# AdaLN transformer block: soft-capped causal attention and two-expert routed feed-forward

A Trainium2 kernel in raw Bass, and a series of changes to it. Each change is traced through the code, then its result is given.

The kernel works through eight units, one per batch and half-sequence, in phases of 16 or 32 attention slots; the two middle batches run in a `Fori` loop. In each slot the tensor engine issues `qk` for the next slot and a trailing `pv` into `o_ps`, the scalar engine forms the capped exponentials in the ring `probs`, and GpSimd masks the diagonal blocks. `PLAN` fills the slots with items, most of them for other units: normalization and projections for later ones, and the output projection, routing, expert steps and gathers for earlier ones. Items that need PSUM alternate between the two halves of `bank`, ordered by `s_bank_full` and `s_bank_free`. The vector engine orders its own dependent operations through `s_chain`, and every DMA stream has a counting semaphore.

## The inputs

The reference program's inputs, by name, type and shape:

~~~text
L0_attn_x: float32 [4, 1024, 128]
L0_attn_Wq: float32 [128, 128]
L0_attn_Wk: float32 [32, 128]
L0_attn_Wv: float32 [32, 128]
L0_attn_Wo: float32 [128, 128]
L0_attn_q_norm_w: float32 [8]
L0_attn_k_norm_w: float32 [8]
L0_ffn_W1: float32 [8, 128, 512]
L0_ffn_b1: float32 [8, 512]
L0_ffn_W2: float32 [8, 512, 128]
L0_ffn_b2: float32 [8, 128]
L0_c: float32 [4, 128]
L0_wmod: float32 [128, 768]
~~~

## The kernel

This version passes the check below. Parts that the changes do not touch are left out, as marked.

~~~python
from contextlib import ExitStack
import numpy as np
import concourse.bass as bass
from concourse import mybir
ALU = mybir.AluOpType
ACT = mybir.ActivationFunctionType
F32 = mybir.dt.float32
BF16 = mybir.dt.bfloat16
I32 = mybir.dt.int32
AX = mybir.AxisListType
P = 128
NB, SEQ, D = 4, 1024, 128
NH, NKV, HD = 16, 4, 8
REP = NH // NKV
NQK = NH + NKV
NE, DFF = 8, 512
NC = DFF // P
QB = 512
TU = QB // P
TB = SEQ // P
NPIECE = 3
KR = NPIECE * NPIECE * HD
CAP = 30.0
SCALE = float(HD) ** -0.5
LN_EPS, RMS_EPS = 1e-5, 1e-6
QKVW = (NH + 2 * NKV) * HD
VW = 32
RING = 4
LAG = 2
KB_OF = (TU, 2 * TU)
SLOTS_OF = (NKV * KB_OF[0], NKV * KB_OF[1])
SLOTS = sum(SLOTS_OF)
assert SLOTS % RING == 0 and SLOTS_OF[0] % RING == 0
SETUP_USES = 1 + NB
PREP = ["stat", "root", "xn", "lnT", "qkv0", "qkv1", "square", "rms", "rroot", "heads", "spin_q", "spin_k",
        "qT", "qT2", "kT", "kT2"]
WITH_BANK = {"lnT", "qkv0", "qkv1", "qT", "kT", "turn", "oT", "wo", "rank", "hsT", "ffn", "w8", "b2"}
STEPS = (2 * QB + NE * (P - 1)) // P
QUARTERS = -(-STEPS // TU)
WROW = 2 * DFF + NC
WRING = 4
LEAD = 2
NOW = 7
def prep_items(back):
    return [(what, 0, back) for what in PREP]
CHAIN = ["oT", "wo", "stat2", "root2", "xn2", "pick", "pick2", "rank", "place", "steps"]
def slot_shape(qb, l):
    kv, kb = divmod(l, KB_OF[qb])
    d = kb - TU * qb
    return kv, kb, max(d, 0) * P, d >= 0
def quarter_steps(q):
    return min(TU, STEPS - TU * q)
def experts(steps, following):
    out = []
    ahead = steps + following
    for j, (u, back) in enumerate(steps):
        items = []
        if u == 0 and j == 0:
            items.append(("hsT", 0, back))
        if u == STEPS - 1 and j + 1 < len(steps):
            items.append(("hsT", 0, steps[j + 1][1]))
        if (u + 1) % TU == 0 and u + 1 < STEPS:
            items.append(("hsT", (u + 1) // TU, back))
        items.append(("ffn", u, back))
        if j + LEAD < len(ahead):
            items.append(("weights", *ahead[j + LEAD]))
        if u == STEPS - 1:
            items.append(("end", 0, back))
        out.append(items)
    return out
EARLY = [(u, 2) for u in range(NOW, STEPS)]
LATE = [(u, 2) for u in range(STEPS)] + [(u, 1) for u in range(NOW)]
LATEST = [(u, back) for back in (2, 1) for u in range(STEPS)]
FIRST = [(u, 1) for u in range(NOW)]
TAIL = [(u, 1) for u in range(STEPS)]
def shift(steps):
    return [(u, back - 1) for u, back in steps[:LEAD]]
def plan(kind, qb):
    nkb, n = KB_OF[qb], SLOTS_OF[qb]
    at = [[] for _ in range(n)]
    def put(slot, *items):
        at[min(slot, n - 1)] += items
    def along(count, first, last):
        long = [QB - slot_shape(qb, l)[2] for l in range(first, last)]
        ends = np.cumsum(long)
        return [first + int(np.searchsorted(ends, (j + 0.5) * ends[-1] / count)) for j in range(count)]
    for k in range(NKV - 1):
        put((k + 1) * nkb + LAG, ("turn", k, 0))
    if (kind, qb) == ("first", 0):
        for slot, item in zip(along(len(PREP), 0, 12), prep_items(-1)):
            put(slot, item)
        put(13, ("stacks", 0, -1), ("v", 0, -1))
        return at
    if qb == 0:
        put(0, ("stacks", 0, -1))
        put(8, ("v", 0, -1))
    elif kind != "last":
        for back, first, last in ((-1, 2, 15), (-2, 15, 30)):
            for slot, item in zip(along(len(PREP), first, last), prep_items(back)):
                put(slot, item)
        put(18, ("stacks", 0, -1))
        put(30, ("v", 0, -1))
    put(LAG, ("turn", NKV - 1, 1))
    for what, slot in zip(CHAIN, (3, 3, 4, 5, 6, 7, 7, 8, 9, 9) if qb else (3, 3, 4, 5, 6, 7, 7, 8, 9, 9)):
        put(slot, (what, 0, 1))
    for t in range(TU):
        put(10 + t, ("scatter", t, 1))
    put(14, ("sorted", 0, 1))
    if qb and kind != "first":
        for t in range(TU):
            put(t, ("gather", t, 3))
        put(2, ("w8", 0, 3))
        put(6, ("b2", 0, 3))
    following = shift(EARLY)
    if kind == "first":
        steps, first, last = FIRST, 18, n
        put(12, ("weights", 0, 1), ("weights", 1, 1))
    elif qb == 0:
        steps, first, last = EARLY, 0, n
        following = shift(LATE)
    elif kind == "mid":
        steps, first, last = LATE, 0, n
    else:
        steps, first, last = LATEST, 0, n
        following = []
    for slot, items in zip(along(len(steps), first, last), experts(steps, following)):
        put(slot, *items)
        if qb and items[-1][0] == "end" and items[-1][2] == 2:
            for t in range(TU):
                put(slot + 2 + t, ("gather", t, 2))
            put(slot + 8, ("w8", 0, 2), ("b2", 0, 2))
    return at
PLAN = {
    (kind, qb): plan(kind, qb) for kind in ("first", "mid", "last") for qb in range(2)
}
def tail():
    out = [("turn", NKV - 1, 1)]
    out += [("gather", t, 2) for t in range(TU)]
    out += [(what, 0, 1) for what in CHAIN]
    out += [("weights", u, 1) for u in range(LEAD)]
    out += [("scatter", t, 1) for t in range(TU)]
    out += [("sorted", 0, 1), ("w8", 0, 2), ("b2", 0, 2)]
    for items in experts(TAIL, []):
        out += items
    out += [("gather", t, 1) for t in range(TU)] + [("w8", 0, 1), ("b2", 0, 1)]
    return out
PLAN_TAIL = tail()
for phase_of in (("first", 1), ("mid", 1)):
    banked = [i for slot in PLAN[phase_of] for i in slot if i[0] in WITH_BANK]
    assert banked[-1] == ("ffn", NOW - 1, 1)
def uses(items):
    return sum(i[0] in WITH_BANK for i in items)
def uses_of(p):
    return sum(uses(s) for s in p)
USES_SETUP = SETUP_USES + uses(prep_items(0))
USES = {kind: uses_of(PLAN[kind, 0]) + uses_of(PLAN[kind, 1]) for kind in ("first", "mid", "last")}
assert USES["mid"] % 2 == 0
def use_base(kind, qb, i):
    if kind == "setup":
        return 0
    base = USES_SETUP + (uses_of(PLAN[kind, 0]) if qb == 1 else 0)
    if kind == "mid":
        base += USES["first"] + i * USES["mid"]
    if kind in ("last", "tail"):
        base += USES["first"] + (NB - 2) * USES["mid"] + (USES["last"] if kind == "tail" else 0)
    return base
def slot_base(b, qb):
    return b * SLOTS + qb * SLOTS_OF[0]
def diagonals(qb, l):
    return sum(slot_shape(qb, i)[3] for i in range(l))
def unit_of(b, qb, back):
    half = (qb - back) % 2
    return b - (back - qb + half) // 2, half, 2 * b + qb - back
def spread(ap, axis, n):
    shape = list(ap.shape)
    assert shape[axis] == 1
    shape[axis] = n
    return ap.broadcast_to(tuple(shape))
def wait(eng, sem, value):
    if isinstance(value, int) and value <= 0:
        return
    eng.wait_ge(sem, value)
CHAIN_LOOP = 178
def adaln_block(nc, x, wqkv, wo, q_w, k_w, weights, b2, c, wmod, rope, out, chain_counts):
    ctx = ExitStack()
    with ctx:
        def sb(name, shape, dt=F32):
            return ctx.enter_context(nc.sbuf_tensor(name, shape, dt))
        def ps(name, shape, dt=F32):
            return ctx.enter_context(nc.psum_tensor(name, shape, dt))
        def sem(name):
            return ctx.enter_context(nc.semaphore(name))
# ... lines 193 to 207 left out
        Q = [sb(f"q_stack{i}", [KR, NH, QB], BF16) for i in range(2)]
        K = [sb(f"k_stack{i}", [KR, i + 1, NKV, QB], BF16) for i in range(2)]
        V = [sb(f"v_pad{i}", [P, KB_OF[i], NKV, VW]) for i in range(2)]
# ... lines 211 to 274 left out
        q_dram = nc.dram_tensor("q_dram", (NB, 2, NPIECE, HD, NH, QB), BF16, kind="Internal").ap()
        k_dram = nc.dram_tensor("k_dram", (NB, 2, NPIECE, HD, NKV, QB), BF16, kind="Internal").ap()
        h_dram = [nc.dram_tensor(f"h_dram{i}", (STEPS * P, D), F32, kind="Internal").ap() for i in range(2)]
        y_dram = [nc.dram_tensor(f"y_dram{i}", (STEPS * P, D), F32, kind="Internal").ap() for i in range(2)]
# ... lines 279 to 319 left out
        def ds(i, n):
            return slice(i, i + n) if isinstance(i, int) else bass.ds(i, n)
        STORES = 2 * NPIECE
        LOADS = (NPIECE + 1, NPIECE + 2)
        CONSTS = 14
        block = ctx.enter_context(nc.Block())
        @block.sync
        def _(sp):
# ... lines 328 to 336 left out
            sp.dma_start(x_all[:, TU:, :], xt[:, TU:, :]).then_inc(s_x, 16)
            sp.dma_start(b2_sb[:, :], b2).then_inc(s_b2, 16)
            sp.wait_ge(s_zero, 1)
            for i in range(2):
                sp.dma_start(h_dram[i].rearrange("(s p) d -> p s d", p=P), spread(y_sb[:, 0, 0:1, :], 1, STEPS)) \
                    .then_inc(s_h_zero, 16)
            def store_pieces(b, half):
                sp.wait_ge(s_split, 2 * (2 * b + half) + 2)
                sp.sem_inc(s_alone, 1)
                for i in range(NPIECE):
                    for dst, src in ((k_dram, k_pieces), (q_dram, q_pieces)):
                        dst = dst[ds(b, 1), half, i, :, :, :].rearrange("a d h t -> h (a d) t")
                        sp.dma_start(dst, src[:, i, :]).then_inc(s_stored, 16)
            def load_stacks(b, qb):
                sp.wait_ge(s_stored, 16 * STORES * (2 * b + qb + 1))
                sp.sem_inc(s_alone, 1)
                wait(sp, s_scored, 2 * (slot_base(b, 0) if qb else slot_base(b, 0) - SLOTS_OF[1]))
                sp.sem_inc(s_alone, 1)
                for half in range(qb + 1):
                    src = k_dram[ds(b, 1), half, :, :, :, :].rearrange("a j d h t -> a (j d) (h t)")
                    sp.dma_start(K[qb][:, half, :, :], spread(src, 0, NPIECE)).then_inc(s_stack[qb], 16)
                for i in range(NPIECE):
                    src = q_dram[ds(b, 1), qb, i, :, :, :].rearrange("a d h t -> a d (h t)")
                    rows = slice(i * NPIECE * HD, (i + 1) * NPIECE * HD)
                    sp.dma_start(Q[qb][rows, :, :], spread(src, 0, NPIECE)).then_inc(s_stack[qb], 16)
            xo = out.rearrange("b (t p) d -> p (b t) d", p=P)
            def store_out(b, qb):
                sp.wait_ge(s_sum, 2 * b + qb + 2)
                sp.sem_inc(s_alone, 1)
                here = ds(b * TB + qb * TU, TU)
                sp.dma_start(xo[:, here, :], x_all[:, here, :]).then_inc(s_out, 16)
            def load_sorted(qb, unit):
                sp.wait_ge(s_scattered, 16 * 2 * TU * (unit + 1))
                sp.sem_inc(s_alone, 1)
                wait(sp, s_turned, QUARTERS * unit)
                sp.sem_inc(s_alone, 1)
                sp.dma_start(h_sorted[:, :, :], h_dram[qb].rearrange("(s p) d -> p s d", p=P)).then_inc(s_sorted, 16)
            def store_y(qb, unit, q):
                sp.wait_ge(s_y_free, QUARTERS * unit + q + 1)
                sp.sem_inc(s_alone, 1)
                if q == 0:
                    wait(sp, s_sum, unit)
                    sp.sem_inc(s_alone, 1)
                n = quarter_steps(q)
                rows = y_dram[qb][q * TU * P:(q * TU + n) * P, :]
                sp.dma_start(rows.rearrange("(s p) d -> p s d", p=P), y_sb[:, q % 2, 0:n, :]).then_inc(s_y_stored[q % 2], 16)
# ... lines 383 to 397 left out
            def phase(b, qb, kind):
                for slot in PLAN[kind, qb]:
                    for item in slot:
                        do(item, b, qb)
# ... lines 402 to 414 left out
        def _(pool):
            own = [0]
            def done(ins):
                own[0] += 1
                ins.then_inc(s_const, 1)
# ... lines 420 to 448 left out
            def pad_values(b, qb):
                pool.wait_ge(s_roped, 2 * b + qb + 1)
                wait(pool, s_pv, slot_base(b, 0) if qb else slot_base(b, 0) - SLOTS_OF[1])
                pool.sem_inc(s_alone, 1)
                src = qkv[:, 0:KB_OF[qb], NQK * HD:].rearrange("p t (k d) -> p t k d", d=HD)
                nc.gpsimd.tensor_copy(V[qb][:, :, :, 0:HD], src).then_inc(s_v[qb], 1)
            def pool_wait(sem, value):
                wait(pool, sem, value)
                pool.sem_inc(s_alone, 1)
            def scatter(qb, unit, t):
                if t == 0:
                    pool_wait(s_xn2, unit + 1)
                    pool_wait(s_place, unit + 1)
                    pool_wait(s_sorted, 16 * unit)
                for j in range(2):
                    to = bass.IndirectOffsetOnAxis(place[:, qb, j, t:t + 1], 0)
                    nc.gpsimd.indirect_dma_start(h_dram[qb], to, xn2[:, t, :], None).then_inc(s_scattered, 16)
            def load_weights(qb, unit, u):
                pool_wait(s_w_row, unit + 1)
                had = u - WRING if u >= WRING else max(range(u, STEPS, WRING)) - STEPS
                pool_wait(s_h1_used, STEPS * unit + had + 1)
                row = bass.IndirectOffsetOnAxis(w_row[:, qb, u:u + 1], 0)
                nc.gpsimd.indirect_dma_start(w_ring[:, u % WRING, :], None, weights, row).then_inc(s_weights[u % WRING], 16)
            def gather(qb, unit, t):
                if t == 0:
                    for i in range(2):
                        pool_wait(s_y_stored[i], 16 * (QUARTERS // 2 * (unit + 1) + 1))
                    pool_wait(s_sum, unit + 1)
                for j in range(2):
                    at = bass.IndirectOffsetOnAxis(place[:, qb, j, t:t + 1], 0)
                    nc.gpsimd.indirect_dma_start(y_tok[:, j, t, :], None, y_dram[qb], at).then_inc(s_gathered, 16)
            def do(item, b, qb):
                kind, which, back = item
                ub, uqb, unit = unit_of(b, qb, back)
                if kind == "v":
                    pad_values(ub, uqb)
                if kind == "scatter":
                    scatter(uqb, unit, which)
                if kind == "weights":
                    load_weights(uqb, unit, which)
                if kind == "gather":
                    gather(uqb, unit, which)
            def phase(b, qb, items):
                for l in range(SLOTS_OF[qb]):
                    g = slot_base(b, qb) + l
                    kv, kb, off, diagonal = slot_shape(qb, l)
                    if diagonal:
                        pool.wait_ge(s_exp, g + 1)
                        pool.sem_inc(s_alone, 1)
                        tri = probs[:, l % RING, :, off:off + P]
                        nc.gpsimd.affine_select(out=tri, in_=tri, compare_op=ALU.is_ge, fill=0.0, base=0,
                                                pattern=[[0, REP], [1, P]], channel_multiplier=-1).then_inc(s_masked, 1)
                    for item in items[l]:
                        do(item, b, qb)
# ... lines 503 to 536 left out
            def exponential(b, qb, l):
                g = slot_base(b, qb) + l
                _, _, off, _ = slot_shape(qb, l)
                p = probs[:, l % RING, :, off:QB]
                act.wait_ge(s_tanh, 2 * g + 2)
                nc.scalar.activation(p, p, ACT.Exp, scale=CAP).then_inc(s_exp, 1)
            def phase(b, qb, last=False):
                n = SLOTS_OF[qb]
                for l in range(n):
                    if l + 1 < n:
                        cap(b, qb, l + 1)
                    elif not last:
                        cap(b + qb, 1 - qb, 0)
                    exponential(b, qb, l)
# ... lines 551 to 559 left out
        def _(pe):
            use = {}
            def begin(kind, qb=0, i=0):
                use.update(base=use_base(kind, qb, i), n=0, parity=use_base(kind, qb, 0) % 2)
            def take():
                n = use["base"] + use["n"]
                wait(pe, s_bank_free, n - 1)
                p = bank[:, (use["parity"] + use["n"]) % 2, :]
                use["n"] += 1
                return p, n
            def read_of(n):
                pe.wait_ge(s_bank_free, n + 1)
            def transposes(p, src_of, rows=P):
                for t in range(TU):
                    last = nc.tensor.transpose(p[0:rows, t * P:(t + 1) * P], src_of(t), ident[:, :])
                last.then_inc(s_bank_full, 1)
# ... lines 576 to 584 left out
            def prep(item, own_b, own_qb, marks):
                kind = item[0]
                b, half, _ = unit_of(own_b, own_qb, item[2])
                if kind == "lnT":
                    pe.wait_ge(s_xn, 2 * b + half + 1)
                    p, n = take()
                    transposes(p, lambda t: xn[:, t, :])
                    marks[kind] = n
                if kind in ("qkv0", "qkv1"):
                    if kind == "qkv0":
                        read_of(marks["lnT"])
                    p, n = take()
                    for t in range(2):
                        i = 2 * (kind == "qkv1") + t
                        last = nc.tensor.matmul(p[:, t * QKVW:(t + 1) * QKVW], h_t[:, i * P:(i + 1) * P], wqkv_t[:, :],
                                                start=True, stop=True)
                    last.then_inc(s_bank_full, 1)
                if kind in ("qT", "kT"):
                    pe.wait_ge(s_roped, 2 * b + half + 1)
                    p, n = take()
                    if kind == "qT":
                        transposes(p, lambda t: rot_b[:, t, 0:NH * HD])
                    else:
                        transposes(p, lambda t: k_rot[:, t, :], rows=NKV * HD)
            def qk(b, qb, l):
                g = slot_base(b, qb) + l
                kv, kb, off, _ = slot_shape(qb, l)
                if l == 0:
                    pe.wait_ge(s_stack[qb], 16 * LOADS[qb] * (b + 1))
                for hh in range(REP):
                    if hh % 2 == 0:
                        wait(pe, s_tanh, 2 * (g - 1) + hh // 2 + 1)
                    last = nc.tensor.matmul(scores[:, hh, off:QB], K[qb][:, kb // TU, kv, kb % TU * P:(kb % TU + 1) * P],
                                            Q[qb][:, kv * REP + hh, off:QB], start=True, stop=True)
                    if hh % 2:
                        last.then_inc(s_scored, 1)
            def pv(b, qb, l):
                g = slot_base(b, qb) + l
                kv, kb, off, diagonal = slot_shape(qb, l)
                if l == 0:
                    pe.wait_ge(s_v[qb], b + 1)
                if kb == 0:
                    wait(pe, s_o, b * 2 * NKV + qb * NKV + kv)
                if diagonal:
                    pe.wait_ge(s_masked, b * 2 * NKV * TU + diagonals(0, qb * SLOTS_OF[0]) + diagonals(qb, l) + 1)
                else:
                    pe.wait_ge(s_exp, g + 1)
                for hh in range(REP):
                    last = nc.tensor.matmul(o_ps[32 * hh:32 * hh + VW, off:QB], V[qb][:, kb, kv, :],
                                            probs[:, l % RING, hh, off:QB], start=(kb == 0),
                                            stop=(kb == KB_OF[qb] - 1))
                last.then_inc(s_pv, 1)
            def finish(item, own_b, own_qb, marks):
                kind, which, back = item
                b, qb, unit = unit_of(own_b, own_qb, back)
                if kind == "turn":
                    k = which
                    pe.wait_ge(s_o, unit * NKV + k + 1)
                    p, n = take()
                    transposes(p, lambda t: o_sb[:, k % 2, t * P:(t + 1) * P])
# ... lines 645 to 676 left out
                if kind == "b2":
                    read_of(marks["w8"])
                    p, n = take()
                    for t in range(TU):
                        last = nc.tensor.matmul(p[:, t * D:(t + 1) * D], w8_t[:, t * P:(t + 1) * P], b2_sb[:, :],
                                                start=True, stop=True)
                    last.then_inc(s_bank_full, 1)
                if kind == "ffn":
                    u, q = which, which // TU
                    if u % TU == 0:
                        read_of(marks["hsT", q])
                    pe.wait_ge(s_weights[u % WRING], 16 * (len(range(u % WRING, STEPS, WRING)) * unit + u // WRING + 1))
                    p, n = take()
                    for ch in range(NC):
# ... lines 691 to 693 left out
                    if u:
                        second(u - 1, unit, marks["ffn"])
                    marks["ffn"] = n
                if kind == "end":
                    second(STEPS - 1, unit, marks["ffn"])
            def second(u, unit, n):
                read_of(n)
                if u % TU == 0:
                    wait(pe, s_y_free, QUARTERS * unit + u // TU)
                for ch in range(NC):
                    last = nc.tensor.matmul(y_ps[:, u % TU, :], h1[:, u % 2, ch, :],
                                            w_ring[:, u % WRING, DFF + ch * D:DFF + (ch + 1) * D],
                                            start=(ch == 0), stop=(ch == NC - 1))
                last.then_inc(s_h1_used, 1)
            def phase(b, qb, kind, i=0):
                begin(kind, qb, i)
                n, marks = SLOTS_OF[qb], dict(ffn=use["base"] - 1)
                items = PLAN[kind, qb]
                before = (b, 0) if qb else (b - 1, 1)
                for l in range(n):
                    if l + 1 < n:
                        qk(b, qb, l + 1)
                    elif (kind, qb) != ("last", 1):
                        qk(b + qb, 1 - qb, 0)
                    for item in items[l]:
                        if item[0] in PREP:
                            prep(item, b, qb, marks)
                        else:
                            finish(item, b, qb, marks)
                    if l >= LAG:
                        pv(b, qb, l - LAG)
                    elif (kind, qb) != ("first", 0):
                        pv(*before, SLOTS_OF[before[1]] + l - LAG)
            marks = {}
            for item in prep_items(0):
                if item[0] in WITH_BANK:
                    prep(item, 0, 0, marks)
            pe.wait_ge(s_silu, 2)
            for b in range(NB):
                p, _ = take()
                nc.tensor.matmul(p[:, :], silu_bc[:, b, :], wmod_sb[:, 2 * D:], start=True, stop=True).then_inc(s_bank_full, 1)
            assert use["n"] == USES_SETUP
            qk(0, 0, 0)
            phase(0, 0, "first")
            pe.wait_ge(s_b2, 16)
            phase(0, 1, "first")
            with pe.Fori(0, NB - 2) as i:
                for qb in range(2):
                    phase(i + 1, qb, "mid", i)
            for qb in range(2):
                phase(NB - 1, qb, "last")
            for l in range(SLOTS_OF[1] - LAG, SLOTS_OF[1]):
                pv(NB - 1, 1, l)
            begin("tail")
            marks = dict(ffn=use["base"] - 1)
            for item in PLAN_TAIL:
                finish(item, NB, 0, marks)
        @block.vector
        def _(dve):
            v = nc.vector
            use, chain = {}, dict(base=0, n=0)
            def link(ins, plain=False):
                chain["n"] += 1
                ins.then_inc(s_chain, 1)
                dve.wait_ge(s_chain, chain["base"] + chain["n"])
                if plain:
                    dve.sem_inc(s_alone, 1)
            def begin(kind, qb=0, i=0):
                use.update(base=use_base(kind, qb, i), n=0, parity=use_base(kind, qb, 0) % 2)
            def full():
                dve.wait_ge(s_bank_full, use["base"] + use["n"] + 1)
                p = bank[:, (use["parity"] + use["n"]) % 2, :]
                use["n"] += 1
                return p
            def rsqrt(y, val, n):
                a, i = nw_a[:, 0:n], nw_i[:, 0:n]
                link(v.tensor_scalar(i, val.bitcast(I32), 1, None, ALU.logical_shift_right))
                link(v.tensor_scalar(y.bitcast(I32), i, -1.0, float(0x5F3759DF), ALU.mult, ALU.add))
                for _ in range(3):
                    link(v.scalar_tensor_tensor(out=a, in0=y, scalar=-0.5, in1=y, op0=ALU.mult, op1=ALU.mult))
                    link(v.tensor_tensor(a, a, val, ALU.mult))
                    link(v.scalar_tensor_tensor(out=y, in0=a, scalar=1.5, in1=y, op0=ALU.add, op1=ALU.mult))
            begin("setup")
            dve.wait_ge(s_exp0, 1)
            link(v.tensor_scalar(silu_w[:, 1, :], silu_w[:, 0, :], 1.0, None, ALU.add))
            link(v.reciprocal(silu_w[:, 1, :], silu_w[:, 1, :]))
            v.tensor_tensor(silu_w[:, 2, :], c_t[:, :], silu_w[:, 1, :], ALU.mult).then_inc(s_silu, 1)
            dve.wait_ge(s_silu, 1)
            v.tensor_copy(silu_bc[:, :, :], spread(silu_w[:, 2, :].rearrange("p (b a) -> p b a", a=1), 2, P)).then_inc(s_silu, 1)
            p = full()
# ... lines 784 to 787 left out
            def prep(item, own_b, own_qb):
                kind = item[0]
                b, half, _ = unit_of(own_b, own_qb, item[2])
                here = slice(half * TU, (half + 1) * TU)
                part = qkv[:, here, 0:NQK * HD]
                q_cols, k_cols, hh = slice(0, NH * HD), slice(NH * HD, NQK * HD), HD // 2
                def heads(ap):
                    return ap.rearrange("p t (h d) -> p t h d", d=HD)
                def table(f, n, count, cols=slice(0, HD)):
                    return spread(rope_w[:, f, n, here, cols].rearrange("p t (a d) -> p t a d", a=1), 2, count)
                def turned(src, n, count):
                    a, r = heads(rot_a[:, :, src]), heads(rot_b[:, :, src])
                    v.tensor_tensor(r[:, :, :, 0:hh], a[:, :, :, hh:], table(1, n, count, slice(0, hh)), ALU.mult)
                    link(v.tensor_tensor(r[:, :, :, hh:], a[:, :, :, 0:hh], table(1, n, count, slice(hh, HD)), ALU.mult))
                    link(v.tensor_tensor(a, a, table(0, n, count), ALU.mult))
                if kind == "stat":
                    for t in range(TU):
                        last = v.bn_stats(stats[:, t, :], x_all[:, ds(b * TB + half * TU + t, 1), :])
                    link(last, plain=True)
                    for t in range(TU):
                        last = v.bn_aggr(mean_var[:, t, :], stats[:, t, :])
                    link(last)
                if kind == "root":
                    link(v.tensor_scalar(var_e[:, :], mean_var[:, :, 1], LN_EPS, None, ALU.add))
                    rsqrt(rstd[:, :], var_e[:, :], TU)
                if kind == "xn":
                    for t in range(TU):
                        last = v.tensor_scalar(xn[:, t, :], x_all[:, ds(b * TB + half * TU + t, 1), :],
                                               mean_var[:, t, 0:1], rstd[:, t:t + 1], ALU.subtract, ALU.mult)
                    last.then_inc(s_xn, 1)
                if kind == "lnT":
                    v.tensor_scalar(h_t[:, :], full(), mod_t[:, 1, ds(b, 1)], mod_t[:, 0, ds(b, 1)],
                                    ALU.mult, ALU.add).then_inc(s_bank_free, 1)
                if kind in ("qkv0", "qkv1"):
                    p, t0 = full(), half * TU + 2 * (kind == "qkv1")
                    if kind == "qkv0":
                        wait(dve, s_v[1], b)
                    v.tensor_copy(qkv[:, t0:t0 + 2, :], p[:, 0:2 * QKVW].rearrange("p (t n) -> p t n", t=2)) \
                        .then_inc(s_bank_free, 1)
                    dve.wait_ge(s_bank_free, use["base"] + use["n"])
                if kind == "square":
                    link(v.tensor_tensor(rot_a[:, :, :], part, part, ALU.mult))
# ... lines 830 to 835 left out
                if kind == "heads":
                    if isinstance(b, int) and b == 0 and half == 0:
                        dve.wait_ge(s_tables, 6)
                    r = spread(rms[:, :].rearrange("p (t h a) -> p t h a", t=TU, a=1), 3, HD)
                    link(v.tensor_tensor(heads(rot_a[:, :, :]), heads(part), r, ALU.mult))
                if kind == "spin_q":
                    turned(q_cols, 0, NH)
                if kind == "spin_k":
                    turned(k_cols, 1, NKV)
                    v.tensor_tensor(rot_b[:, :, q_cols], rot_b[:, :, q_cols], rot_a[:, :, q_cols], ALU.add)
                    v.tensor_tensor(k_rot[:, :, :], rot_b[:, :, k_cols], rot_a[:, :, k_cols], ALU.add).then_inc(s_roped, 1)
                if kind in ("qT", "kT"):
                    p, pieces, rows = (full(), q_pieces, P) if kind == "qT" else (full(), k_pieces, NKV * HD)
                    if kind == "qT":
                        wait(dve, s_stored, 16 * STORES * (2 * b + half))
                    p, left = p[0:rows, :], rest[0:rows, :]
                    link(v.tensor_copy(pieces[:, 0, :], p))
                    v.tensor_tensor(left, p, pieces[:, 0, :], ALU.subtract).then_inc(s_bank_free, 1)
                    dve.wait_ge(s_bank_free, use["base"] + use["n"])
                if kind in ("qT2", "kT2"):
                    pieces, rows = (q_pieces, P) if kind == "qT2" else (k_pieces, NKV * HD)
                    left = rest[0:rows, :]
                    link(v.tensor_copy(pieces[:, 1, :], left))
                    v.tensor_tensor(pieces[:, 2, :], left, pieces[:, 1, :], ALU.subtract).then_inc(s_split, 1)
            def evacuate(b, qb, k):
                g = slot_base(b, qb) + (k + 1) * KB_OF[qb]
                dve.wait_ge(s_pv, g)
                v.tensor_copy(o_sb[:, k % 2, :], o_ps[:, :]).then_inc(s_o, 1)
            def keep_y(unit, q):
                n = quarter_steps(q)
                dve.wait_ge(s_h1_used, STEPS * unit + q * TU + n)
                dve.wait_ge(s_y_stored[q % 2], 16 * (QUARTERS // 2 * unit + q // 2 + 1))
                v.tensor_copy(y_sb[:, q % 2, 0:n, :], y_ps[:, 0:n, :]).then_inc(s_y_free, 1)
            def finish(item, own_b, own_qb):
                kind, which, back = item
                b, qb, unit = unit_of(own_b, own_qb, back)
                res = x_all[:, ds(b * TB + qb * TU, TU), :]
                if kind == "turn":
                    k, p = which, full()
                    o = p.rearrange("p (t h r) -> p t h r", t=TU, h=REP)
                    link(v.reciprocal(den[:, :, :], o[:, :, :, HD]))
                    d = spread(den[:, :, :].rearrange("p t (h a) -> p t h a", a=1), 3, HD)
                    to = o_tok[:, :, k * REP * HD:(k + 1) * REP * HD].rearrange("p t (h d) -> p t h d", d=HD)
                    v.tensor_tensor(to, o[:, :, :, 0:HD], d, ALU.mult).then_inc(s_bank_free, 1)
                if kind == "oT":
                    v.tensor_copy(o_t[:, :], full()).then_inc(s_bank_free, 1)
                if kind == "wo":
                    p = full()
                    ga = spread(gates[:, ds(b, 1), 0, :], 1, TU)
                    v.tensor_tensor(attn[:, :, :], p.rearrange("p (t d) -> p t d", t=TU), ga, ALU.mult) \
                        .then_inc(s_bank_free, 1)
                    dve.wait_ge(s_bank_free, use["base"] + use["n"])
                    link(v.tensor_tensor(res, res, attn[:, :, :], ALU.add), plain=True)
                if kind == "stat2":
                    for t in range(TU):
                        last = v.bn_stats(stats2[:, t, :], x_all[:, ds(b * TB + qb * TU + t, 1), :])
                    link(last, plain=True)
                    for t in range(TU):
                        last = v.bn_aggr(mean_var2[:, t, :], stats2[:, t, :])
                    link(last)
                if kind == "root2":
                    link(v.tensor_scalar(var_e[:, :], mean_var2[:, :, 1], LN_EPS, None, ALU.add))
                    rsqrt(rstd2[:, :], var_e[:, :], TU)
                if kind == "xn2":
                    wait(dve, s_scattered, 16 * 2 * TU * unit)
                    for t in range(TU):
                        last = v.tensor_scalar(xn2[:, t, :], x_all[:, ds(b * TB + qb * TU + t, 1), :],
                                               mean_var2[:, t, 0:1], rstd2[:, t:t + 1], ALU.subtract, ALU.mult)
                    last.then_inc(s_xn2, 1)
                    dve.wait_ge(s_xn2, unit + 1)
                s, m, r, over, sg = (pick_f[:, i, :] for i in range(5))
                if kind == "pick":
# ... lines 908 to 915 left out
                if kind == "pick2":
# ... lines 917 to 924 left out
                    link(v.tensor_scalar(near[:, :, :], near[:, :, :], NE - 1, None, ALU.bitwise_and))
                    v.tensor_scalar(w8[:, qb, :, :], near[:, :, :], 1.0, 0.5, ALU.is_le, ALU.mult).then_inc(s_w8, 1)
                if kind == "rank":
                    v.tensor_copy(rank[:, :, :, :].rearrange("p i t e -> p (i t e)"), full()[:, 0:2 * TU * NE]) \
                        .then_inc(s_bank_free, 1)
                    dve.wait_ge(s_bank_free, use["base"] + use["n"])
                    for t in range(1, TU):
                        link(v.tensor_tensor(rank[:, 1, t, :], rank[:, 1, t, :], rank[:, 1, t - 1, :], ALU.add))
# ... lines 933 to 957 left out
                if kind == "hsT":
                    q, w = which, quarter_steps(which) * P
                    p = full()
                    wait(dve, s_h1_used, STEPS * unit + ((q - 1) * TU if q >= 2 else (QUARTERS - 1) * TU - STEPS if q == 0 else 0))
                    v.tensor_scalar(h2_t[:, q % 2, 0:w], p[:, 0:w], mod_t[:, 4, ds(b, 1)], mod_t[:, 3, ds(b, 1)],
                                    ALU.mult, ALU.add).then_inc(s_bank_free, 1)
                    dve.sem_inc(s_turned, 1)
                if kind == "w8":
                    v.tensor_copy(w8_t[:, :], full()[0:NE, :]).then_inc(s_bank_free, 1)
                if kind == "b2":
                    p = full()
                    dve.wait_ge(s_gathered, 16 * 2 * TU * (unit + 1))
                    y0, y1 = y_tok[:, 0, :, :], y_tok[:, 1, :, :]
                    link(v.tensor_tensor(y0, y0, y1, ALU.add))
                    v.scalar_tensor_tensor(out=y0, in0=y0, scalar=0.5, in1=p.rearrange("p (t d) -> p t d", t=TU),
                                           op0=ALU.mult, op1=ALU.add).then_inc(s_bank_free, 1)
                    dve.wait_ge(s_bank_free, use["base"] + use["n"])
                    gb = spread(gates[:, ds(b, 1), 1, :], 1, TU)
                    link(v.tensor_tensor(y0, y0, gb, ALU.mult))
                    v.tensor_tensor(res, res, y0, ALU.add).then_inc(s_sum, 1)
                if kind == "ffn":
                    u, p = which, full()
                    if u < 2:
                        wait(dve, s_h1_used, STEPS * unit)
                    else:
                        dve.wait_ge(s_h1_used, STEPS * unit + u - 1)
                    for ch in range(NC):
                        last = v.tensor_scalar(h1[:, u % 2, ch, :], p[:, ch * P:(ch + 1) * P],
                                               w_ring[:, u % WRING, 2 * DFF + ch:2 * DFF + ch + 1], 0.0, ALU.add, ALU.max)
                    last.then_inc(s_bank_free, 1)
                    if u and u % TU == 0:
                        keep_y(unit, u // TU - 1)
                if kind == "end":
                    keep_y(unit, QUARTERS - 1)
            def phase(b, qb, kind, i=0):
                begin(kind, qb, i)
                items = PLAN[kind, qb]
                before = (b, 0) if qb else (b - 1, 1)
                nkb = KB_OF[qb]
                for l in range(SLOTS_OF[qb]):
                    for item in items[l]:
                        if item[0] in PREP:
                            prep(item, b, qb)
                        else:
                            finish(item, b, qb)
                    ended, k = (l + 1 - LAG) % nkb == 0, (l + 1 - LAG) // nkb - 1
                    if ended and k >= 0:
                        evacuate(b, qb, k)
                    elif ended and k == -1 and (kind, qb) != ("first", 0):
                        evacuate(*before, NKV - 1)
            dve.wait_ge(s_const, CONSTS)
            v.tensor_copy(step_no[:, :, :], step_i[:, :, :])
            link(v.tensor_copy(row_no[:, :], row_i[:, :]))
            dve.wait_ge(s_x0, 16)
            for item in prep_items(0):
                prep(item, 0, 0)
            for b in range(NB):
                p = full()
                v.tensor_copy(gates[:, b, 0, :], p[:, 0:D])
                v.tensor_copy(gates[:, b, 1, :], p[:, 3 * D:4 * D])
                v.tensor_copy(mod_pick[:, b, 0, :], p[:, D:D + 2])
                v.tensor_scalar(mod_pick[:, b, 1, :], p[:, 2 * D:2 * D + 2], 1.0, None, ALU.add).then_inc(s_bank_free, 1)
                dve.wait_ge(s_bank_free, use["base"] + use["n"])
            for b in range(0, NB, 2):
                g = gates[:, b:b + 2, :, :].rearrange("p b i d -> p (b i d)")
                size = y_tok[:, 0, :, :].rearrange("p t d -> p (t d)")
# ... lines 1024 to 1026 left out
                link(v.scalar_tensor_tensor(out=g, in0=g, scalar=-1.0, in1=size, op0=ALU.add, op1=ALU.mult))
            dve.wait_ge(s_x, 16)
            phase(0, 0, "first")
            dve.wait_ge(s_h_zero, 32)
            phase(0, 1, "first")
            before_loop = chain["n"]
            with dve.Fori(0, NB - 2) as i:
                chain.update(base=before_loop + i * CHAIN_LOOP, n=0)
                for qb in range(2):
                    phase(i + 1, qb, "mid", i)
                chain_counts["loop"] = chain["n"]
            chain.update(base=before_loop + (NB - 2) * CHAIN_LOOP, n=0)
            for qb in range(2):
                phase(NB - 1, qb, "last")
            evacuate(NB - 1, 1, NKV - 1)
            begin("tail")
            for item in PLAN_TAIL:
                finish(item, NB, 0)
def rope_tables():
    inv = (np.float32(1.0) / np.float32(10000.0) ** (np.arange(0, HD, 2, dtype=np.float32) / np.float32(HD))).astype(np.float32)
    angle = np.outer(np.arange(SEQ, dtype=np.float32), inv).astype(np.float32)
    angle = np.concatenate([angle, angle], axis=-1)
    sign = np.where(np.arange(HD) < HD // 2, -1.0, 1.0).astype(np.float32)
    return np.stack([np.cos(angle), np.sin(angle) * sign]).astype(np.float32)
def kernel(**inputs):
# ... lines 1052 to 1071 left out
    args = [nc.dram_tensor(n, a.shape, mybir.dt.from_np(a.dtype), kind="ExternalInput").ap() for n, a in arrays.items()]
    args.append(nc.dram_tensor("out", (NB, SEQ, D), F32, kind="ExternalOutput").ap())
# ... lines 1074 to 1079 left out
~~~

## The check

Each version is built for the chip and then run in the instruction-level simulator with its race detector on. The run must end, and the outputs must be finite and agree with the reference within bounds. A version can fail by a data race (a PSUM bank conflict among them), a semaphore race, a deadlock, NaN or inf, wrong values, a read of memory that it has not written, or a refusal by the build. The simulator fills memory that was never written with NaN and refuses most reads of bytes that still belong to an earlier tile.

## Change 1, to the kernel above

~~~diff
--- before.py
+++ after.py
@@ -26,7 +26,6 @@
 QKVW = (NH + 2 * NKV) * HD
 VW = 32
 RING = 4
-LAG = 2
 KB_OF = (TU, 2 * TU)
 SLOTS_OF = (NKV * KB_OF[0], NKV * KB_OF[1])
 SLOTS = sum(SLOTS_OF)
@@ -85,7 +84,7 @@
         ends = np.cumsum(long)
         return [first + int(np.searchsorted(ends, (j + 0.5) * ends[-1] / count)) for j in range(count)]
     for k in range(NKV - 1):
-        put((k + 1) * nkb + LAG, ("turn", k, 0))
+        put((k + 1) * nkb + 1, ("turn", k, 0))
     if (kind, qb) == ("first", 0):
         for slot, item in zip(along(len(PREP), 0, 12), prep_items(-1)):
             put(slot, item)
@@ -100,12 +99,12 @@
                 put(slot, item)
         put(18, ("stacks", 0, -1))
         put(30, ("v", 0, -1))
-    put(LAG, ("turn", NKV - 1, 1))
-    for what, slot in zip(CHAIN, (3, 3, 4, 5, 6, 7, 7, 8, 9, 9) if qb else (3, 3, 4, 5, 6, 7, 7, 8, 9, 9)):
+    put(1, ("turn", NKV - 1, 1))
+    for what, slot in zip(CHAIN, (2, 3, 3, 4, 4, 5, 5, 6, 7, 7) if qb else (2, 3, 4, 4, 5, 5, 6, 7, 7, 7)):
         put(slot, (what, 0, 1))
     for t in range(TU):
-        put(10 + t, ("scatter", t, 1))
-    put(14, ("sorted", 0, 1))
+        put(8 + t, ("scatter", t, 1))
+    put(12, ("sorted", 0, 1))
     if qb and kind != "first":
         for t in range(TU):
             put(t, ("gather", t, 3))
@@ -715,15 +714,15 @@
                         qk(b, qb, l + 1)
                     elif (kind, qb) != ("last", 1):
                         qk(b + qb, 1 - qb, 0)
+                    if l:
+                        pv(b, qb, l - 1)
+                    elif (kind, qb) != ("first", 0):
+                        pv(*before, SLOTS_OF[before[1]] - 1)
                     for item in items[l]:
                         if item[0] in PREP:
                             prep(item, b, qb, marks)
                         else:
                             finish(item, b, qb, marks)
-                    if l >= LAG:
-                        pv(b, qb, l - LAG)
-                    elif (kind, qb) != ("first", 0):
-                        pv(*before, SLOTS_OF[before[1]] + l - LAG)
             marks = {}
             for item in prep_items(0):
                 if item[0] in WITH_BANK:
@@ -742,8 +741,7 @@
                     phase(i + 1, qb, "mid", i)
             for qb in range(2):
                 phase(NB - 1, qb, "last")
-            for l in range(SLOTS_OF[1] - LAG, SLOTS_OF[1]):
-                pv(NB - 1, 1, l)
+            pv(NB - 1, 1, SLOTS_OF[1] - 1)
             begin("tail")
             marks = dict(ffn=use["base"] - 1)
             for item in PLAN_TAIL:
@@ -801,6 +799,7 @@
                     link(v.tensor_tensor(r[:, :, :, hh:], a[:, :, :, 0:hh], table(1, n, count, slice(hh, HD)), ALU.mult))
                     link(v.tensor_tensor(a, a, table(0, n, count), ALU.mult))
                 if kind == "stat":
+                    dve.sem_inc(s_alone, 1)
                     for t in range(TU):
                         last = v.bn_stats(stats[:, t, :], x_all[:, ds(b * TB + half * TU + t, 1), :])
                     link(last, plain=True)
@@ -887,6 +886,7 @@
                     dve.wait_ge(s_bank_free, use["base"] + use["n"])
                     link(v.tensor_tensor(res, res, attn[:, :, :], ALU.add), plain=True)
                 if kind == "stat2":
+                    dve.sem_inc(s_alone, 1)
                     for t in range(TU):
                         last = v.bn_stats(stats2[:, t, :], x_all[:, ds(b * TB + qb * TU + t, 1), :])
                     link(last, plain=True)
@@ -995,16 +995,15 @@
                 before = (b, 0) if qb else (b - 1, 1)
                 nkb = KB_OF[qb]
                 for l in range(SLOTS_OF[qb]):
+                    if l == 0 and (kind, qb) != ("first", 0):
+                        evacuate(*before, NKV - 1)
+                    elif l and l % nkb == 0:
+                        evacuate(b, qb, l // nkb - 1)
                     for item in items[l]:
                         if item[0] in PREP:
                             prep(item, b, qb)
                         else:
                             finish(item, b, qb)
-                    ended, k = (l + 1 - LAG) % nkb == 0, (l + 1 - LAG) // nkb - 1
-                    if ended and k >= 0:
-                        evacuate(b, qb, k)
-                    elif ended and k == -1 and (kind, qb) != ("first", 0):
-                        evacuate(*before, NKV - 1)
             dve.wait_ge(s_const, CONSTS)
             v.tensor_copy(step_no[:, :, :], step_i[:, :, :])
             link(v.tensor_copy(row_no[:, :], row_i[:, :]))
~~~

The change issues each `pv` one slot behind its own instead of two, ahead of the slot's items, and moves `evacuate`, the turns, `CHAIN` and the scatters earlier. Two things are to be checked: whether `s_pv` and `s_o` still order every `pv` write of `o_ps` against the `evacuate` that reads it, and whether `place` is rewritten only after the earlier gathers that index with it have finished.

In slot `l` the tensor engine now issues `pv(b, qb, l - 1)` ahead of the items, and its last matmul adds one to `s_pv`. When `l % nkb == 0` the vector engine opens the slot with `evacuate`, which awaits `slot_base(b, qb) + l`, the count after exactly that `pv`. The next writer, `pv` of slot `l` with `kb == 0`, awaits `s_o` at `b * 2 * NKV + qb * NKV + kv`, the number of copies made by then. Slot 0 does the same for `before`, and the closing `pv` raises `s_pv` to 192, the final wait. Neither side needs an item of its own slot first, so both directions are ordered without a circle.

`place` is split by half, so a unit shares its part with the unit two earlier. With `qb` 1, that unit's gathers go out in slots 0 to 3, `b2` in slot 6 awaits their full `s_gathered` count, and `place` follows in slot 7. With `qb` 0 and in the tail, the preceding phase's `b2` already awaited it. Each rewrite follows the finished gathers.

Verdict: it passes the check.

Result: the version passed the check.

## Change 2, on top of change 1

This one passes the check and is taken as given; later changes start from it.

~~~diff
--- before.py
+++ after.py
@@ -799,7 +799,6 @@
                     link(v.tensor_tensor(r[:, :, :, hh:], a[:, :, :, 0:hh], table(1, n, count, slice(hh, HD)), ALU.mult))
                     link(v.tensor_tensor(a, a, table(0, n, count), ALU.mult))
                 if kind == "stat":
-                    dve.sem_inc(s_alone, 1)
                     for t in range(TU):
                         last = v.bn_stats(stats[:, t, :], x_all[:, ds(b * TB + half * TU + t, 1), :])
                     link(last, plain=True)
@@ -886,7 +885,6 @@
                     dve.wait_ge(s_bank_free, use["base"] + use["n"])
                     link(v.tensor_tensor(res, res, attn[:, :, :], ALU.add), plain=True)
                 if kind == "stat2":
-                    dve.sem_inc(s_alone, 1)
                     for t in range(TU):
                         last = v.bn_stats(stats2[:, t, :], x_all[:, ds(b * TB + qb * TU + t, 1), :])
                     link(last, plain=True)
~~~

## Change 3, on top of change 2

~~~diff
--- before.py
+++ after.py
@@ -108,8 +108,7 @@
     if qb and kind != "first":
         for t in range(TU):
             put(t, ("gather", t, 3))
-        put(2, ("w8", 0, 3))
-        put(6, ("b2", 0, 3))
+        put(6, ("w8", 0, 3), ("b2", 0, 3))
     following = shift(EARLY)
     if kind == "first":
         steps, first, last = FIRST, 18, n
~~~

The change moves the `w8` item of the unit three back from slot 2 to slot 6, directly before its `b2`. Two things are to be checked: whether the transposes into `w8_t` read that unit's `w8` before `pick2` writes the same half for a later unit, and whether `b2`'s matmuls read `w8_t` only after the vector engine's copy into it.

With `qb` 1, `pick2` in slot 5 writes `w8[:, qb, :, :]` for the unit one back; in phase (1, 1) that is unit 2, half 0. The moved item transposes `w8` of unit 0, also half 0, and slot 6 now reads `rank`, `w8`, `b2`. On the tensor engine `take` for use `n` awaits `s_bank_free` at `n - 1`. Between slot 5's `ffn` and `w8` only `rank` takes a bank, so `w8` waits until that `ffn` has been freed. The vector engine frees it after `pick2`, which stands ahead of the expert items in slot 5. The transposes therefore always read after the overwrite.

`b2` opens with `read_of(marks["w8"])`, and the increment it awaits sits on `v.tensor_copy(w8_t[:, :], full()[0:NE, :])`, so its matmuls do follow the copy.

What was copied, however, is unit 2's expert choice, and unit 0's tokens receive biases picked for other tokens. Every access is ordered, so nothing races; the same happens to unit 2 with 4 and unit 4 with 6. The first halves of batches 0 to 2 come out wrong.

Verdict: it gives wrong values.

Result: the version gave wrong values.

~~~text
output 0 (4, 1024, 128): relative error 3.542e-02 (under 2e-2 is asked for); farthest at (0, 36, 93): 1.553541660308838 for 1.2558629512786865
~~~

## Change 4, on top of change 2

~~~diff
--- before.py
+++ after.py
@@ -26,6 +26,7 @@
 QKVW = (NH + 2 * NKV) * HD
 VW = 32
 RING = 4
+LAG = 2
 KB_OF = (TU, 2 * TU)
 SLOTS_OF = (NKV * KB_OF[0], NKV * KB_OF[1])
 SLOTS = sum(SLOTS_OF)
@@ -741,7 +742,8 @@
                     phase(i + 1, qb, "mid", i)
             for qb in range(2):
                 phase(NB - 1, qb, "last")
-            pv(NB - 1, 1, SLOTS_OF[1] - 1)
+            for l in range(SLOTS_OF[1] - LAG, SLOTS_OF[1]):
+                pv(NB - 1, 1, l)
             begin("tail")
             marks = dict(ffn=use["base"] - 1)
             for item in PLAN_TAIL:
~~~

The change brings back `LAG = 2` and, after the last phase, issues `pv` for the final two slots instead of the final one. Two things are to be checked: whether each slot's product is accumulated into `o_ps` exactly once, and whether `s_pv` reaches the value that the final `evacuate` awaits only when the last `pv` has completed.

Inside a phase, slot `l` issues `pv(b, qb, l - 1)`, so slot 31 of the last phase already issues `pv` for slot 30. The added loop `range(SLOTS_OF[1] - LAG, SLOTS_OF[1])` covers 30 and 31. Slot 30 has `kb` 6, so its matmuls run with `start` false, and its product is added to columns 256 to 511 of `o_ps` twice.

`slot_base(3, 1)` is 160. After slot 29's product `s_pv` stands at 190, the first `pv` of slot 30 makes it 191, the repeat 192, and slot 31 would make it 193. The final `evacuate(NB - 1, 1, NKV - 1)` awaits 160 + 4 * 8 = 192, so the repeat releases it. Its `v.tensor_copy(o_sb[:, k % 2, :], o_ps[:, :])` then reads all 512 columns while slot 31's matmuls write columns 384 to 511 of the same bank and partitions, with nothing ordering the two. The Trainium skill's PSUM page makes that a bank collision. It is met at this copy, before the doubled product could show in the compared output.

Verdict: it fails with a data race.

Result: the version failed with a data race.

~~~text
PsumBankConflict: PSUM bank conflict (core 0): DVE READ(o_ps) and the earlier PE WRITE(o_ps) both use PSUM bank 4, partitions 0-31, and nothing orders them: the earlier instruction is PE instruction #2862 and engine DVE is only synchronized with PE instructions through #2861. Two engines may not access one 2048-byte PSUM bank within the same 32-partition quadrant at the same time, reads included and whether or not their bytes overlap (here partitions 0-31 on PE and 0-127 on DVE): the bank is one single-ported RAM per partition and the hardware does not arbitrate. On trn2 the NEFF runs to completion and NRT reports TRAINIUM_NC_ERROR_TYPE_PSUM_COLLISION (NRT_EXEC_COMPLETED_WITH_ERR, code 1004), a colliding read can return corrupted data and a colliding Activation or DVE write is mostly dropped; measured for every pairing of a PE write, an Activation read or write and a DVE read or write in one block, clean across quadrants and across banks. Order the two with a semaphore wait, or put them on different banks. (neuron-cc's scheduler fences such pairs, in a pass concourse does not run; Tile serializes the accesses to each PSUM bank.)
[cut]
~~~
